# A change to a kernel

A Trainium2 kernel in raw Bass. Each change is traced through the code before it is run; then its result is given, and at the end why.

## The inputs

From the reference program:

~~~python
kernel_name = 'mk_perceiver_d2_seqx_r4_6d7c9e'
~~~

The reference program's inputs, by name, type and shape:

~~~text
x: float32 [1, 128, 256]
ctx_1024: float32 [1, 12544, 256]
mask_BxSxS2_ff1: float32 [1, 128, 12544]
L0_xattn_Wq: float32 [256, 256]
L0_xattn_bq: float32 [256]
L0_xattn_Wk: float32 [256, 256]
L0_xattn_bk: float32 [256]
L0_xattn_Wv: float32 [256, 256]
L0_xattn_bv: float32 [256]
L0_attn_ln1_w: float32 [256]
L0_attn_ln1_b: float32 [256]
L0_attn_q_w: float32 [64, 256]
L0_attn_q_b: float32 [64]
L0_attn_k_w: float32 [64, 256]
L0_attn_k_b: float32 [64]
L0_attn_v_w: float32 [256, 256]
L0_attn_v_b: float32 [256]
L0_attn_o_w: float32 [256, 256]
L0_attn_o_b: float32 [256]
L0_attn_ln2_w: float32 [256]
L0_attn_ln2_b: float32 [256]
L0_attn_f1_w: float32 [1024, 256]
L0_attn_f1_b: float32 [1024]
L0_attn_f2_w: float32 [256, 1024]
L0_attn_f2_b: float32 [256]
L0_ffn_w_gate: float32 [1024, 256]
L0_ffn_w_up: float32 [1024, 256]
L0_ffn_w_down: float32 [256, 1024]
L1_xattn_Wq: float32 [256, 256]
L1_xattn_bq: float32 [256]
L1_xattn_Wk: float32 [256, 256]
L1_xattn_bk: float32 [256]
L1_xattn_Wv: float32 [256, 256]
L1_xattn_bv: float32 [256]
L1_xattn_Wo: float32 [256, 256]
L1_xattn_bo: float32 [256]
L1_attn_time_decay: float32 [256]
L1_attn_time_first: float32 [256]
L1_attn_time_mix: float32 [256]
L1_attn_combined_mix: float32 [256]
L1_attn_Wk: float32 [256, 256]
L1_attn_Wv: float32 [256, 256]
L1_attn_Wr: float32 [256, 256]
L1_attn_Wo: float32 [256, 256]
L1_ffn_w1: float32 [1024, 256]
L1_ffn_conv_w: float32 [1024, 1, 3]
L1_ffn_conv_b: float32 [1024]
L1_ffn_w2: float32 [256, 1024]
~~~

## The kernel

This version passes the check below. Parts that the changes do not touch are left out, as marked.

~~~python
from contextlib import ExitStack
import concourse.bass as bass
from concourse import mybir
ALU = mybir.AluOpType
ACT = mybir.ActivationFunctionType
F32 = mybir.dt.float32
BF16 = mybir.dt.bfloat16
AX_X = mybir.AxisListType.X
P = 128
D = 256
DC = D // P
H = 16
HD = D // H
# ... lines 14 to 26 left out
ROUND = 12582912.0
MASK_SCALE = 1e-4
# ... lines 29 to 32 left out
def perceiver(nc, a, out):
    with ExitStack() as ctx:
        def sb(name, shape, dt=F32):
            return ctx.enter_context(nc.sbuf_tensor(name, shape, dt))
        signals = {}
        def sig(name):
            if name not in signals:
                signals[name] = ctx.enter_context(nc.semaphore(name))
            return signals[name]
        ps_scores = ctx.enter_context(nc.psum_tensor("ps_scores", [P, 4, 512], F32))
        ps_max = ctx.enter_context(nc.psum_tensor("ps_max", [P, 2, 512], F32))
        ps_proj = ctx.enter_context(nc.psum_tensor("ps_proj", [P, 512], F32))
        ps_out = ctx.enter_context(nc.psum_tensor("ps_out", [P, 512], F32))
# ... lines 46 to 51 left out
        values = [sb(f"values{b}", [P, GT, H, VW]) for b in range(2)]
# ... lines 53 to 56 left out
        tile_max = sb("tile_max", [P, H, 2])
        block_max = sb("block_max", [P, H])
        max_wide = [sb(f"max_wide{b}", [P, 4, 4, 32], BF16) for b in range(2)]
        max_rows = [sb(f"max_rows{b}", [P, 4 * P], BF16) for b in range(2)]
        max_step = [sb(f"max_step{b}", [P, H]) for b in range(2)]
        decay = [sb(f"decay{b}", [P, H]) for b in range(2)]
        out_t = sb("out_t", [P, 512])
        acc = sb("acc", [P, H, HD + 1])
        rden = sb("rden", [P, H])
        ident = sb("ident", [P, P])
        ident16 = sb("ident16", [P, P], BF16)
# ... lines 68 to 81 left out
        small = sb("small", [P, 96])
# ... lines 83 to 105 left out
        dd, ee = cut(masks, [4 * DC * P, 4 * DC * P])
        hp, hc, hs = [three(x, FC) for x in cut(masks, [FC * (P + 2), FC * P, FC * P])]
        hq, hqt = [x.bitcast(BF16) for x in cut(room_t, [FF // 2, FF // 2])]
        b_f1, conv_w, conv_b = small[:, 0:8], small[:, 8:32].rearrange("p (c w) -> p c w", c=FC), small[:, 32:40]
        t_decay, t_first, t_mix, c_mix = (small[:, 40 + 2 * n:42 + 2 * n] for n in range(4))
# ... lines 111 to 117 stand in the diff
            at = 2 * FF * n if n < 3 else 4 * DC * D + 2 * FF * (n - 3)
            return room_w[:, at:at + 2 * FF]
        PIECE = 512
        PIECES = 2 * FF // PIECE
        TERN_AT = (1, 2, 5, 7)
# ... lines 123 to 127 left out
        def run_max(m):
            return max_wide[m % 2][:, :, :, 0:1].rearrange("p (c z) g o -> p c g (z o)", c=DC)
# ... lines 130 to 145 left out
        def maxima_of(m):
            return H * halves(m)
# ... lines 148 to 151 left out
        def half_cols(m, half):
            return slice(HALF * half, HALF * half + width(m))
        def is_split(m):
            return m in (NG, NG + 1)
        def stage(m, t=0):
            return m + max(0, min(m - NG, 2)) + int(is_split(m) and t >= SPLIT)
        def in_stage(m, t):
            return t - SPLIT if is_split(m) and t >= SPLIT else t
        def block_of(s):
            m = s - max(0, min((s - NG + 1) // 2, 2))
            return m, is_split(m) and stage(m) == s
# ... lines 163 to 169 left out
        def chained(m, t):
# ... lines 171 to 174 left out
            return stage(m + 1) if t == (CHAIN_AT if size(m + 1) == GT else LONE_FROM) else None
        def rowed(m, t):
            return stage(m, SPLIT) if is_split(m) and t == SPLIT - 1 else stage(m + 1) if t == ROWS_AT and m % NG + 1 < NG else None
        def lone(m, t):
            return m % NG == NG - 1 or m % NG == NG - 2 and t >= LONE_FROM
        def lone_at(m, t):
            return t - LONE_FROM if m % NG == NG - 2 else GT - LONE_FROM + t
        def spare(m, t):
            return lone(m, t) and lone_at(m, t) > 0
        def scores_in(m, t, half):
            if lone(m, t) and t % 2 and half == 0:
                return ps_max[:, :, :]
            return ps_scores[:, 2 * half:2 * half + 2, :]
        def pair_bank(i):
            return (ps_scores[:, 0:2, :], ps_scores[:, 2:4, :], ps_max[:, :, :])[i % 3]
# ... lines 190 to 194 left out
        def sums_turned_in(m, t):
            return in_stage(m, t) == SUMS_AT and stage(m, t) > STAGES_OF[m // NG][0]
# ... lines 197 to 199 left out
        CHAIN_AT, ROWS_AT = 6, 7
        def count_at(m, t):
            l, n = divmod(m, NG)
            own, now, ahead = (0, 0, 0), (0, 0, 0), (0, 0, 0)
            if m == NG:
                own = ((2, 2, 2), (2, 2, 2), (2, 2, 0))[t] if t < SPLIT - 1 else own
# ... lines 206 to 212 stand in the diff
                now = ((2, 0, 2), (2, 0, 2), (2, 0, 0))[t] if t < 3 else now
            elif n + 1 < NG and t <= CHAIN_AT:
                now = (2, 0, 2 if t < CHAIN_AT else 0)
            if n + 2 < NG and m != NG:
# ... lines 217 to 231 stand in the diff
                            upto = min(at + count[k], maxima_of(to)) if count[k] else at
                            here += [(to, j) for j in range(at, upto)]
                            if count[k]:
                                done[to] = upto
                        swapped = k == 0 and len(here) == 2 and (m == 0 or m >= NG and sum(count[1] for count in counts) == 2)
                        two = m > 0 and k == 0 and len(here) == 2 and not swapped
                        for i, (to, j) in enumerate(here):
                            if i == 0 and two or i == 1 and swapped:
# ... lines 240 to 245 stand in the diff
            assert all(done[m] == maxima_of(m) for m in range(NG * l, NG * (l + 1))), done
        KEYS_AT = {0: 0, 2: 1, 4: 2, 6: 3}
        VALUES_AT = {1: 0, 3: 1, 5: 2, 7: 3}
        def tiles_of(u):
            return slice(2 * u, 2 * u + 2)
        LATE_SUMS_AT, LATE_AT = (BLOCKS - 2, 3), (BLOCKS - 2, 5)
# ... lines 252 to 257 stand in the diff
            return (ps_max[:, 0, :], ps_max[:, 1, :], ps_proj)[MAX_BANK[m, j]]
        FIRST = [("k", 0, j, ("k_copied", j + 1)) for j in range(4)]
        FIRST += [("v", 0, u, ("v_copied", u + 1)) for u in range(4)]
        FIRST += [("k", 1, j, ("k_copied", 4 + j + 1)) for j in range(4)]
# ... lines 262 to 276 left out
        def beside_bank(u):
            return (ps_out, ps_proj)[u % 2]
        def hidden_bank(half):
            return (ps_max[:, 0, :], ps_scores[:, 0, :])[half].bitcast(BF16)[:, 0:512]
        def between_bank(u):
            return (ps_max[:, 1, :], ps_out)[u % 2]
# ... lines 283 to 286 left out
        def tap_bank(c):
            return (ps_scores[:, 0, 0:P], ps_scores[:, 1, 0:P], ps_max[:, 0, 0:P], ps_max[:, 1, 0:P])[c % 4]
# ... lines 289 to 291 left out
        def _(sp):
            def need(name, value):
                if value > 0:
                    sp.wait_ge(sig(name), value)
            def row(dst, name, n, said):
                sp.dma_start(dst, a[name].rearrange("(o n) -> o n", o=1).to_broadcast([P, n])).then_inc(sig(said), 16)
            def col(dst, name):
                sp.dma_start(dst, a[name]).then_inc(sig("consts"), 16)
            def load_ctx(m):
                need("v_ready", values0(m - 2))
                need("k_ready", keys0(m - 2))
                first = GT * (m % NG)
                sp.dma_start(ctx_t[m % 3][:, 0:size(m), :, :], a["ctx_t"][:, first:first + size(m)]).then_inc(sig(f"ctx_loaded{m % 3}"), 16)
            def load_first_ctx(half):
                at = slice(4 * half, 4 * (half + 1))
                sp.dma_start(ctx_t[0][:, at, :, :], a["ctx_t"][:, at]).then_inc(sig(f"first_ctx{half}"), 16)
            def load_mask_n(m):
                need("max_free", maxima0(m - 1))
                first = GT * m
                sp.dma_start(three(mask_n[m % 2], GT)[:, 0:size(m), :], a["mask_n"][:, first:first + size(m)]).then_inc(sig(f"mask_n_loaded{m % 2}"), 16)
            def load_mask_t(m):
                need("scores_biased", tile0(m - 1))
                need("bias_added", 2 * tile0(m - 1))
# ... lines 315 to 382 left out
        def _(pool):
            def need(name, value):
                if value > 0:
                    pool.wait_ge(sig(name), value)
            nc.gpsimd.memset(ident[:, :], 0.0).then_inc(sig("pool_fill"), 1)
            nc.gpsimd.memset(ident16[:, :], 0.0).then_inc(sig("pool_fill"), 1)
# ... lines 389 to 395 left out
            for b in range(2):
                nc.gpsimd.memset(max_wide[b][:, :, :, :], 0.0).then_inc(sig("wide_filled"), 1)
# ... lines 398 to 408 left out
            def ternary(i):
# ... lines 410 to 416 left out
                if step == 0:
                    ins = nc.gpsimd.tensor_scalar(w, w, w_scale[:, n:n + 1], -1.0, ALU.mult, ALU.max)
                elif step == 1:
                    ins = nc.gpsimd.tensor_scalar(w, w, 1.0, ROUND, ALU.min, ALU.add)
                else:
                    ins = nc.gpsimd.tensor_scalar(tern[n][:, cols], w, ROUND, None, ALU.subtract)
                ins.then_inc(sig("tern_rounded"), 1)
# ... lines 424 to 437 left out
            def max_change(m):
                pool.wait_ge(sig("max_chain"), 2 * m + 2)
# ... lines 440 to 446 left out
            for half in range(2):
                cols = slice(HALF * half, HALF * (half + 1))
# ... lines 449 to 454 left out
            for m in range(BLOCKS):
# ... lines 456 to 460 left out
                for t in range(size(m)):
                    if l == 0 and not lone(m, t):
                        add_bias(m, t)
                    if in_stage(m, t) == 0 and stage(m, t) > STAGES_OF[l][0]:
                        decay_sums(stage(m, t) - 1)
# ... lines 466 to 473 left out
                    if TAPS_AT <= m < TAPS_AT + FC // 2 and t in (1, 3, 5):
# ... lines 475 to 478 left out
                        nc.gpsimd.tensor_scalar(tap(c, k), ident[:, :], conv_w[:, c, k:k + 1], None, ALU.mult).then_inc(sig("taps"), 1)
                    if l == 0 and n + 1 < NG and t in (4, 6) and t // 5 < halves(m + 1):
                        bias(m + 1, t // 5)
                if n == NG - 1:
                    decay_sums(stage(m, size(m) - 1))
# ... lines 484 to 505 left out
        def _(act):
            def need(name, value):
                if value > 0:
                    act.wait_ge(sig(name), value)
            def ln_root(k):
                act.wait_ge(sig("ln_var"), k + 1 - int(k > 1))
                nc.scalar.activation(stat[:, 9:10], stat[:, 7:8], ACT.Sqrt, bias=ln_eps).then_inc(sig("ln_std"), 1)
            def ln_root_twice(k):
                act.wait_ge(sig("ln_var"), k + 1)
                nc.scalar.activation(stat[:, 31:32], stat[:, 7:8], ACT.Sqrt, bias=ln_eps2, scale=1.0 + LN_EPS).then_inc(sig("ln_std"), 1)
                nc.scalar.activation(stat[:, 9:10], stat[:, 7:8], ACT.Sqrt, bias=ln_eps).then_inc(sig("ln_std"), 1)
# ... lines 517 to 519 left out
            def turned(k, src, dst):
                act.wait_ge(sig("turned"), k + 1)
                nc.scalar.copy(dst, src).then_inc(sig("turned_copied"), 1)
            def turned_scaled(k, w, b):
# ... lines 524 to 526 left out
                nc.scalar.activation(xn_t[:, 1, :], ps_max[:, 0, P:2 * P], ACT.Identity, scale=w[:, 1:2] if w is not None else 1.0,
# ... lines 528 to 532 left out
            def keys_out(m, j, bank=ps_proj):
# ... lines 534 to 538 left out
                nc.scalar.activation(k_full[m % 3][:, oc, half_cols(m, half)], bank[:, 0:width(m)], ACT.Identity,
                                     bias=bk[m // NG][:, oc:oc + 1]).then_inc(sig("k_copied"), 1)
            def values_out(m, u, bank=ps_proj):
                act.wait_ge(sig("v_ready"), values0(m) + u + 1)
                at = tiles_of(u)
                if m > 1:
                    act.wait_ge(sig("pv_done"), tile0(m - 2) + min(at.stop, size(m - 2)))
                nc.scalar.copy(values[m % 2][:, at, :, 0:HD],
                               bank[:, 0:D * (at.stop - at.start)].rearrange("p (t h d) -> p t h d", h=H, d=HD)).then_inc(sig("v_copied"), 1)
            def max_out(m):
# ... lines 549 to 559 stand in the diff
                nc.scalar.copy(out_t[:, :], ps_out[:, :]).then_inc(sig("sums_copied"), 1)
            def copy_second(T):
                act.wait_ge(sig("scores_ready"), 2 * T + 2)
                need("pv_done", T - 1)
                for k in range(2):
                    nc.scalar.copy(prob(T, 1)[:, 512 * k:512 * (k + 1)], ps_scores[:, 2 + k, :]).then_inc(sig("scores_copied"), 1)
            def exp_in_place(m, t, half):
                T = tile0(m) + t
                if lone(m, t):
# ... lines 569 to 572 left out
            def exp_scores(m, t, half):
                T = tile0(m) + t
                act.wait_ge(sig("scores_ready"), 2 * T + half + 1)
                need("pv_done", T - 1)
                nc.scalar.activation(prob(T, half), scores_in(m, t, half).rearrange("p a n -> p (a n)"), ACT.Exp).then_inc(sig(f"exp_done{half}"), 1)
            def stage_sums(m, t):
                if in_stage(m, t) == 0 and stage(m, t) > STAGES_OF[m // NG][0]:
                    sums_out(stage(m, t) - 1)
            def lent_out(m, t):
# ... lines 582 to 588 stand in the diff
                if values_at(m, t):
                    values_out(*values_at(m, t))
            def between_out(*units):
                for u in units:
                    what, m, j = BETWEEN[u]
                    (keys_out if what == "k" else values_out)(m, j, between_bank(u))
            for l in range(2):
# ... lines 596 to 598 left out
                turned(4 * l, ps_max[:, 0, 0:D], xn_t[:, :, :].rearrange("p c t -> p (c t)"))
# ... lines 600 to 602 left out
                nc.scalar.activation(q_high[:, :, :, :].rearrange("p c z q -> p (c z q)"), ps_max[:, 1, :], ACT.Identity,
                                     scale=1.0 if l else MASK_SCALE).then_inc(sig("q_copied"), 1)
                nc.scalar.copy(q_pad[:, :, :].rearrange("p c n -> p (c n)"), ps_max[:, 1, :]).then_inc(sig("q_copied"), 1)
# ... lines 606 to 619 left out
                rows_out(NG * l)
# ... lines 621 to 623 left out
                for n in range(NG):
                    m = NG * l + n
                    for t in range(size(m)):
                        T = tile0(m) + t
                        if l == 0 and lone(m, t):
                            stage_sums(m, t)
                            exp_in_place(m, t, 1)
                            exp_in_place(m, t, 0)
                            lent_out(m, t)
                            projected(m, t)
                        elif l == 0:
                            copy_second(T)
# ... lines 636 to 643 stand in the diff
                            exp_scores(m, t, int(lone(m, t)))
                            exp_scores(m, t, 1 - int(lone(m, t)))
                            lent_out(m, t)
                            projected(m, t)
                        if rowed(m, t):
                            max_out(rowed(m, t))
                sums_out(STAGES_OF[l][1] - 1)
                if l == 0:
# ... lines 652 to 660 left out
                    nc.scalar.copy(feat_t[0:FEAT, :], ps_max[0:FEAT, 0, 0:D]).then_inc(sig("feat_t_ready"), 1)
                    between_out(3)
                    turned(2, ps_max[:, 0, 0:D], xn_t[:, :, :].rearrange("p c t -> p (c t)"))
# ... lines 664 to 668 left out
                    for c in range(FC):
                        act.wait_ge(sig("f1_ready"), 4 * (c // 4) + 4)
                        nc.scalar.activation(three(gelu, FC)[:, c, :], ps_scores[:, c // 4, 128 * (c % 4):128 * (c % 4) + 128],
# ... lines 672 to 679 left out
                    nc.scalar.copy(bigt.bitcast(BF16)[:, 0:D], ps_max[:, 0, :].bitcast(BF16)[:, 0:D]).then_inc(sig("xq_ready"), 1)
                    for half in range(2):
                        act.wait_ge(sig("gate_ready"), half + 1)
                        act.wait_ge(sig("scales_made"), 2)
                        nc.scalar.activation(gelu[:, 512 * half:512 * (half + 1)], ps_scores[:, half, :], ACT.Silu,
                                             scale=stat[:, 20:21]).then_inc(sig("silu_ready"), 1)
                    between_out(9, 10, 11)
                    for half in range(2):
                        act.wait_ge(sig("hq_turned"), half + 1)
                        nc.scalar.copy(bigt.bitcast(BF16)[:, 512 * half:512 * (half + 1)], hidden_bank(half)).then_inc(sig("hq_ready"), 1)
# ... lines 690 to 692 left out
            nc.scalar.copy(three(rt)[:, :, 1:P + 1], ps_max[:, 1, 0:D].rearrange("p (c t) -> p c t", c=DC)).then_inc(sig("turned_copied"), 1)
# ... lines 694 to 698 left out
            nc.scalar.activation(num, ps_scores[:, 2, 0:D], ACT.Exp, scale=-1.0).then_inc(sig("r_exp"), 1)
# ... lines 700 to 706 left out
            nc.scalar.copy(xn_t[:, :, :].rearrange("p c t -> p (c t)").bitcast(BF16)[:, 0:D], ps_max[:, 0, :].bitcast(BF16)[:, 0:D]).then_inc(sig("gq_ready"), 1)
# ... lines 708 to 721 left out
            for half in range(2):
                act.wait_ge(sig("sq_turned"), half + 1)
                nc.scalar.copy(hqt[:, 512 * half:512 * (half + 1)], ps_max[:, half, :].bitcast(BF16)[:, 0:512]).then_inc(sig("sq_ready"), 1)
        @block.vector
        def _(dve):
            links = [0]
            def link(ins):
                links[0] += 1
                ins.then_inc(sig("dve_link"), 1)
                dve.wait_ge(sig("dve_link"), links[0])
            def note(ins):
                links[0] += 1
                ins.then_inc(sig("dve_link"), 1)
            def out_(ins, name, value=1):
                ins.then_inc(sig(name), 1)
                dve.wait_ge(sig(name), value)
            def need(name, value):
                if value > 0:
                    dve.wait_ge(sig(name), value)
            v = nc.vector
            def ln(k, src, dst, then):
# ... lines 743 to 746 left out
                ins = v.tensor_scalar(dst, src, stat[:, 6:7], stat[:, 10:11], ALU.subtract, ALU.mult)
                if then:
                    out_(ins, then[0], then[1])
                else:
                    link(ins)
            def scaled(k, w, b):
                dve.wait_ge(sig("turned"), k)
                v.tensor_scalar(xn_t[:, 0, :], ps_scores[:, 3, 0:P], w[:, 0:1] if w is not None else 1.0, b[:, 0:1], ALU.mult, ALU.add).then_inc(sig("first_scaled"), 1)
            def ln_quant(k, src, dst, wn, at, name):
                link(v.bn_stats(stat[:, 0:6], src))
                ins = v.bn_aggr(stat[:, 6:8], stat[:, 0:6])
                ins.then_inc(sig("ln_var"), 1)
# ... lines 759 to 769 left out
                for n, w in enumerate(wn):
                    v.tensor_scalar(stat[:, at + n:at + n + 1], stat[:, 33:34], w_inv[:, w:w + 1], None, ALU.mult).then_inc(sig("scales_made"), 1)
# ... lines 772 to 776 left out
            def quant_halves(src, dst, w, at, arrived, name):
# ... lines 778 to 784 left out
                for half in range(2):
                    cols = slice(512 * half, 512 * (half + 1))
                    rounded(src(half), tmp_big(FF)[:, cols], dst[:, cols]).then_inc(sig(name), 1)
                note(v.tensor_scalar(stat[:, at:at + 1], stat[:, 13:14], 1.0 / 127.0, w_inv[:, w:w + 1], ALU.mult, ALU.mult))
# ... lines 789 to 791 left out
            def maximum(m, j):
                c, half, zz, g = max_of(m, j)
                h, J = 8 * c + 2 * g + zz, maxima0(m) + j
                if j == 0:
                    need("max_chain", 2 * stage(m))
                dve.wait_ge(sig("max_ready"), J + 1)
                if m < NG:
                    if j == 0:
                        dve.wait_ge(sig(f"mask_n_loaded{m % 2}"), m // 2 * 16 + 16)
                    need("max_free", J - 1)
                    ins = v.tensor_tensor_reduce(unread[:, j % 2, 0:width(m)], max_bank(m, j)[:, 0:width(m)], mask_n[m % 2][:, half_cols(m, half)],
                                                 1.0, -3e38, ALU.add, ALU.max, tile_max[:, h, half:half + 1])
                else:
                    ins = v.tensor_reduce(tile_max[:, h, half:half + 1], max_bank(m, j)[:, 0:width(m)], AX_X, ALU.max)
                ins.then_inc(sig("max_free"), 1)
            def pair_maximum(m, i):
                c, half, zz, g = max_of(m, 2 * i)
                if i == 0:
                    need("max_chain", 2 * stage(m))
                dve.wait_ge(sig("max_ready"), maxima0(m) + 2 * i + 2)
                v.tensor_reduce(tile_max[:, :, half].rearrange("p (c g z) -> p c g z", c=DC, z=2)[:, c, g:g + 2, zz],
                                pair_bank(i)[:, :, 0:HALF], AX_X, ALU.max).then_inc(sig("max_free"), 2)
            def chain(m):
                c = sig("max_chain")
                of, first = block_of(m)
                one = first or halves(of) == 1
                dve.wait_ge(sig("max_free"), maxima0(of) + (H if one else 2 * H))
# ... lines 819 to 825 stand in the diff
                    dve.wait_ge(sig("wide_filled"), 2)
                need("max_turned", m - 1)
                need("max_changes", m)
                v.tensor_tensor(run_max(m), by_head(block_max), run_max(m - 1), ALU.max).then_inc(c, 1)
                dve.wait_ge(c, 2 * m + 2)
            def weight_scales(sums, cols, ready):
# ... lines 832 to 834 left out
                out_(v.tensor_copy(w_inv[:, cols], w_mean[:, cols]), "w_scaled", 1 + cols.start // 3)
# ... lines 836 to 844 left out
            def add_sums(m, bank=ps_proj):
                dve.wait_ge(sig("acc_decayed"), m + 1)
                dve.wait_ge(sig("sums_turned"), m + 1)
                v.tensor_tensor(acc[:, :, :], acc[:, :, :], bank[:, :].rearrange("p (h w) -> p h w", h=H)[:, :, 0:HD + 1],
                                ALU.add).then_inc(sig("acc_added"), 1)
            def bias_first(m, t):
# ... lines 851 to 854 left out
                need("pv_done", T - 1)
                v.tensor_tensor(prob(T, 0).rearrange("p (h q) -> p h q", h=8),
                                ps_scores[:, 0:2, :].rearrange("p a (h q) -> p (a h) q", q=P),
                                three(mask_t[m % 2], GT)[:, t, :].unsqueeze(1).to_broadcast([P, 8, P]),
                                ALU.add).then_inc(sig("scores_biased"), 1)
            def bias_last(m, t):
                T = tile0(m) + t
                dve.wait_ge(sig("bias_t"), 2 * m + 1 + (t >= 4))
                need("pv_done", T - 1)
                for half in (1, 0):
                    dve.wait_ge(sig("scores_ready"), 2 * T + 1 + half)
                    v.tensor_tensor(prob(T, half).rearrange("p (h q) -> p h q", h=8),
                                    scores_in(m, t, half).rearrange("p a (h q) -> p (a h) q", q=P),
                                    three(mask_t[m % 2], GT)[:, t, :].unsqueeze(1).to_broadcast([P, 8, P]),
                                    ALU.add).then_inc(sig("last_biased"), 1)
# ... lines 870 to 875 stand in the diff
            for l in range(2):
                x_in = xs[l]
                ln(5 * l, x_in[:, :], xn[:, :], ("xn_ready", l + 1))
                link(v.memset(qz, 0.0))
# ... lines 880 to 884 left out
                for zz in range(2):
                    def of_half(x):
                        return x.rearrange("p (e z d) -> p e z d", z=2, d=HD)[:, :, zz, :]
                    if l == 0:
                        ins = v.tensor_scalar(qz5[:, zz, :, zz, :], of_half(qf), HD ** -0.5, None, ALU.mult)
                    else:
                        ins = v.scalar_tensor_tensor(out=qz5[:, zz, :, zz, :], in0=of_half(ps_proj[:, 0:D]), scalar=HD ** -0.5,
                                                     in1=of_half(bq[1][:, :]), op0=ALU.mult, op1=ALU.add)
                    ins.then_inc(sig("qz_ready"), 1)
# ... lines 894 to 896 left out
                if l == 0:
                    for j in range(2 * H):
                        maximum(0, j)
                else:
                    for i in range(H // 2):
                        pair_maximum(NG, i)
                chain(NG * l)
                for n in range(NG):
                    m = NG * l + n
                    for t in range(size(m)):
                        behind_scores, behind_weighing, ahead = MAXIMA[m, t]
# ... lines 908 to 919 stand in the diff
                            dve.wait_ge(sig("consts"), 16 * 10)
                            dve.wait_ge(sig("vectors"), 16 * 5 * DC)
                            note(v.tensor_tensor(xs[0][:, :], xs[0][:, :], bv[:, :], ALU.add))
                            dve.wait_ge(sig("q_bias1"), 16)
# ... lines 924 to 926 left out
                        if (m, t) == LATE_AT:
                            weight_scales(ps_proj[:, 0:2], slice(3, 5), "late_w_sums")
# ... lines 929 to 932 left out
                        if (m, t) == (0, WEIGHTS_AT):
                            weight_scales(ps_scores[:, 0, 0:3], slice(0, 3), "w_sums")
# ... lines 935 to 938 left out
                add_sums(STAGES_OF[l][1] - 1)
                dve.wait_ge(sig("acc_added"), STAGES_OF[l][1])
                link(v.reciprocal(rden[:, :], acc[:, :, HD]))
                ins = v.tensor_tensor(hd(xn[:, :] if l else probs[:, 1, 0:D]), acc[:, :, 0:HD], rden[:, :].unsqueeze(2).to_broadcast([P, H, HD]), ALU.mult)
                if l == 1:
                    out_(ins, "ov_ready")
                else:
                    link(ins)
                if l == 0:
# ... lines 948 to 983 left out
                    def gated(half):
                        cols = slice(512 * half, 512 * (half + 1))
                        dve.wait_ge(sig("gate_ready"), 3 + half)
                        dve.wait_ge(sig("silu_ready"), 1 + half)
                        link(v.scalar_tensor_tensor(out=big[:, cols], in0=ps_scores[:, 2 + half, :], scalar=stat[:, 21:22],
# ... lines 989 to 1010 left out
            for c in range(DC):
                now, before, after = r3[:, c, 1:P + 1], r3[:, c, 0:P], r3[:, c, 2:P + 2]
                if c == 0:
                    link(v.tensor_scalar(xm3[:, c, :], now, t_mix[:, c:c + 1], None, ALU.mult))
# ... lines 1015 to 1017 left out
                ins = v.scalar_tensor_tensor(out=xm3[:, c, :], in0=(before, after)[c], scalar=c_mix[:, c:c + 1], in1=xm3[:, c, :],
                                             op0=ALU.mult, op1=ALU.add)
                ins.then_inc(sig("xm_ready"), 1)
            dve.wait_ge(sig("krv_ready"), 1)
            out_(v.tensor_scalar(kk, ps_scores[:, 0, 0:D], 60.0, None, ALU.min), "k_min")
# ... lines 1023 to 1063 left out
            for half in range(2):
                dve.wait_ge(sig("w1_ready"), half + 1)
                v.tensor_tensor(hp[:, 4 * half:4 * half + 4, 1:P + 1], ps_scores[:, half, :].rearrange("p (c t) -> p c t", t=P),
                                step_row.unsqueeze(1).to_broadcast([P, 4, P]), ALU.mult).then_inc(sig("hidden_ready"), 1)
# ... lines 1068 to 1078 left out
            quant_halves(lambda half: ps_scores[:, 2 + half, :], hq, 4, 26, turned_back, "sq_made")
# ... lines 1080 to 1083 left out
        def _(pe):
            mm, tr = nc.tensor.matmul, nc.tensor.transpose
            def need(name, value):
                if value > 0:
                    pe.wait_ge(sig(name), value)
            def turn(src, dst):
                for c in range(DC):
                    last = tr(dst[:, P * c:P * (c + 1)], src[:, P * c:P * (c + 1)], ident[:, :])
                return last
            def turn_apart(src):
                for c in range(DC):
                    last = tr((ps_scores[:, 3, 0:P], ps_max[:, 0, P:2 * P])[c], src[:, P * c:P * (c + 1)], ident[:, :])
                return last
            def project(dst, w, src=xn_t):
                for c in range(DC):
                    last = mm(dst, src[:, c, :], w[:, c, :], start=(c == 0), stop=(c == DC - 1))
# ... lines 1100 to 1102 left out
            def values_whole(m, u, bank):
# ... lines 1104 to 1107 left out
                for t in range(at.start, at.stop):
                    for c in range(DC):
                        last = mm(bank[:, D * (t - at.start):D * (t - at.start + 1)], ctx_t[m % 3][:, t, c, :], wv[l][:, c, :],
                                  start=(c == 0), stop=(c == DC - 1))
                last.then_inc(sig("v_ready"), 1)
            def keys_whole(m, j, bank):
# ... lines 1114 to 1117 left out
                for c in range(DC):
                    last = mm(bank[:, 0:HALF], wk[l][:, c, P * oc:P * (oc + 1)], ctx_t[m % 3][:, 4 * half:4 * half + 4, c, :],
                              start=(c == 0), stop=(c == DC - 1))
                last.then_inc(sig("k_ready"), 1)
            def values_in(m, u, bank=ps_proj):
# ... lines 1123 to 1127 left out
                for t in range(at.start, at.stop):
                    for c in range(DC):
                        for g in range(4):
                            keys = slice(32 * g, 32 * (g + 1))
                            last = mm(bank[32 * g:32 * (g + 1), D * (t - at.start):D * (t - at.start + 1)], ctx_t[m % 3][:, t, c, keys],
                                      wv[l][:, c, :], start=(c == 0), stop=(c == DC - 1))
                last.then_inc(sig("v_ready"), 1)
            def keys_in(m, j, bank=ps_proj):
# ... lines 1136 to 1142 left out
                for c in range(DC):
                    for g in range(4):
                        dims = slice(P * oc + 32 * g, P * oc + 32 * (g + 1))
                        last = mm(bank[32 * g:32 * (g + 1), 0:width(m)], wk[l][:, c, dims], ctx_t[m % 3][:, 4 * half:min(4 * half + 4, size(m)), c, :],
                                  start=(c == 0), stop=(c == DC - 1))
                last.then_inc(sig("k_ready"), 1)
            def product(m, j, bank):
                c, half, zz, g = max_of(m, j)
                rows = slice(32 * g, 32 * (g + 1))
                mm(bank[:, 0:width(m)], q_high[rows, c, zz, :],
                   k_high[m % 2][rows, c, half_cols(m, half)], start=True, stop=True).then_inc(sig("max_ready"), 1)
            def maximum(m, j):
                J = maxima0(m) + j
                if m == 0 and j in (0, H // 2):
                    pe.wait_ge(sig("first_high"), 1 + j // (H // 2))
                elif j == 0 or max_of(m, j)[0] > max_of(m, j - 1)[0]:
                    pe.wait_ge(sig("k_high"), 2 * m + max_of(m, j)[0])
                if m == 0 and j == 2:
                    pe.wait_ge(sig("q_copied"), 2)
                if m == 0:
                    need("max_free", J - 3)
                elif MAX_BANK[m, j] == 2:
# ... lines 1165 to 1170 stand in the diff
                    pe.wait_ge(sig("k_high"), 2 * m + 1)
                if i == 2:
                    pe.wait_ge(sig("q_copied"), 4)
                need("max_free", maxima0(m) + 2 * (i - 2))
                for k in range(2):
                    product(m, 2 * i + k, pair_bank(i)[:, k, :])
            def scores(m, t):
                T = tile0(m) + t
                if in_stage(m, t) == 0:
                    pe.wait_ge(sig("max_copied"), stage(m, t) + 1)
# ... lines 1181 to 1184 left out
                if spare(m, t):
                    pe.wait_ge(sig("max_free"), maxima0(NG * (m // NG + 1)))
                if m < NG and spare(m, t):
                    pe.wait_ge(sig("last_biased"), 2 * lone_at(m, t) - 1)
                elif m < NG:
                    need("scores_biased", T)
                    need("scores_copied", 2 * T)
# ... lines 1192 to 1195 left out
                for g in range(4):
                    rows = slice(32 * g, 32 * (g + 1))
                    mm(banks[g], minus16[rows, :], max_rows[stage(m, t) % 2][rows, :], start=True, stop=True)
                for c in range(DC):
                    for g in range(4):
                        rows = slice(32 * g, 32 * (g + 1))
                        last = mm(banks[g][:, D * c:D * (c + 1)], k_full[m % 3][rows, c, P * t:P * (t + 1)],
                                  q_pad[rows, c, :], start=False, stop=True, skip_group_check=True)
                        if c == DC - 1 and g % 2 == 1:
                            last.then_inc(sig("scores_ready"), 1)
            def weigh(m, t):
# ... lines 1207 to 1211 left out
                if in_stage(m, t) == 0:
                    need("sums_copied", stage(m, t))
                first = int(lone(m, t))
                for half in (first, 1 - first):
                    if half == first or m < NG or lone(m, t):
                        pe.wait_ge(sig(f"exp_done{half}"), T + 1)
                    for j, h in enumerate(HEADS[half]):
                        g, c, o = h % 4, h // 4, place(h)
                        last = mm(ps_out[VW * g:VW * (g + 1), P * c:P * (c + 1)], values[m % 2][:, t, h, :],
                                  prob(T, half)[:, P * o:P * (o + 1)], start=(in_stage(m, t) == 0 and half == first and j < 4), stop=ends_stage(m, t),
                                  skip_group_check=True)
                    if m < NG and lone(m, t) and half == first:
                        proj_free(None)
                        mm(ps_proj[0:32, 0:P], ident[:, 0:32], ident[:, :], start=True, stop=True)
                last.then_inc(sig("pv_done"), 1)
            def turn_sums(m, bank=ps_proj):
                pe.wait_ge(sig("sums_copied"), m + 1)
# ... lines 1229 to 1234 stand in the diff
                    last = tr(bank[:, :].bitcast(BF16)[:, P * r:P * (r + 1)], max_wide[m % 2][:, r, :, :].rearrange("p g w -> p (g w)"), ident16[:, :])
                last.then_inc(sig("max_turned"), 1)
            read_by = [None]
            def proj_free(then):
                if read_by[0]:
                    pe.wait_ge(sig(read_by[0][0]), read_by[0][1])
                read_by[0] = then
            def lent(m, t):
                if m < NG and lone(m, t):
                    pe.wait_ge(sig("last_biased"), 2 * lone_at(m, t) + 2)
                else:
# ... lines 1246 to 1253 stand in the diff
                    keys_in(k, j)
                if values_at(m, t):
                    k, u = values_at(m, t)
                    proj_free(("v_copied", values0(k) + u + 1))
                    values_in(k, u)
# ... lines 1259 to 1275 left out
            def idle_products(n, bank=ps_out):
                for _ in range(n):
                    mm(bank[:, 0:D], ident[:, :], wq[0][:, 0, :], start=True, stop=True)
            def idents(n):
                for _ in range(n):
                    mm(ps_out[:, 0:P], ident[:, :], ident[:, :], start=True, stop=True)
            pe.wait_ge(sig("idents"), 3)
            idents(4)
            for l in range(2):
                pe.wait_ge(sig("xn_ready"), l + 1)
                turn(xn, ps_max[:, 0, :]).then_inc(sig("turned"), 1)
# ... lines 1287 to 1291 left out
                if l == 1:
                    idle_products(1, ps_scores[:, 1, :])
# ... lines 1294 to 1299 left out
                for zz in range(2):
                    for c in range(DC):
                        last = tr(ps_max[:, 1, P * (2 * c + zz):P * (2 * c + zz + 1)], qz[:, D * zz + P * c:D * zz + P * (c + 1)], ident[:, :])
# ... lines 1303 to 1311 left out
                if l == 0:
                    for j in range(2 * H):
# ... lines 1314 to 1317 left out
                else:
                    for i in range(H // 2):
# ... lines 1320 to 1323 left out
                read_by[0] = ("max_copied", NG * l + 1)
                if l == 1:
                    idle_products(1, ps_proj)
                turn_max(NG * l)
# ... lines 1328 to 1331 left out
                for n in range(NG):
                    m = NG * l + n
                    for t in range(size(m)):
                        scores(m, t)
# ... lines 1336 to 1349 stand in the diff
                            pe.wait_ge(sig("abs_sums"), 3)
                            mm(lent(m, t)[:, 0:3], ones[:, :], w_sum[:, 0:3], start=True, stop=True).then_inc(sig("w_sums"), 1)
                        if (m, t) == LATE_AT:
# ... lines 1353 to 1365 stand in the diff
                if l == 1:
                    idle_products(1, ps_max[:, 1, :])
                turn_sums(STAGES_OF[l][1] - 1)
                if l == 1:
                    idle_products(1, ps_max[:, 1, :])
                if l == 0:
                    between_in(0, 1, 2)
                pe.wait_ge(sig("acc_added"), STAGES_OF[l][1])
                if l == 0:
# ... lines 1375 to 1382 left out
                    for n in range(2):
                        last = tr(ps_max[0:FEAT, 0, P * n:P * (n + 1)], feat[:, FEAT * n:FEAT * (n + 1)], ident[:, :])
                    last.then_inc(sig("feat_turned"), 1)
                    pe.wait_ge(sig("feat_t_ready"), 1)
                    mm(ps_proj[:, 0:P], feat_t[0:FEAT, P:2 * P], feat_t[0:FEAT, 0:P], start=True, stop=True).then_inc(sig("att_ready"), 1)
                    pe.wait_ge(sig("att_masked"), 1)
                    pe.wait_ge(sig("v_one"), 1)
                    mm(ps_proj[:, 0:D + 1], att, vone[:, 0:D + 1], start=True, stop=True).then_inc(sig("num_ready"), 1)
                    between_in(4)
                    pe.wait_ge(sig("lin_ready"), 1)
                    turn(tmp, ps_max[:, 0, :]).then_inc(sig("turned"), 1)
# ... lines 1394 to 1401 left out
                    for c in range(FC):
                        for k in range(DC):
                            last = mm(ps_scores[:, c // 4, P * (c % 4):P * (c % 4 + 1)], w_f1[:, k, P * c:P * (c + 1)], xn_t[:, k, :],
                                      start=(k == 0), stop=(k == DC - 1))
                        last.then_inc(sig("f1_ready"), 1)
                    for c in range(FC):
                        pe.wait_ge(sig("gelu_ready"), c + 1)
                        last = mm(ps_proj[:, 0:D], three(gelu, FC)[:, c, :], w_f2[:, c, :], start=(c == 0), stop=(c == FC - 1))
# ... lines 1410 to 1413 left out
                    for c in range(DC):
                        last = tr(ps_max[:, 0, :].bitcast(BF16)[:, P * c:P * (c + 1)], xq[:, P * c:P * (c + 1)], ident16[:, :])
# ... lines 1416 to 1419 left out
                    for n in range(2):
                        for half in range(2):
                            for k in range(DC):
                                last = mm(ps_scores[:, 2 * n + half, :], xqt[:, P * k:P * (k + 1)],
# ... lines 1424 to 1427 left out
                    for half in range(2):
                        pe.wait_ge(sig("hq_made"), half + 1)
                        for c in range(4):
                            at = 512 * half + P * c
                            last = tr(hidden_bank(half)[:, P * c:P * (c + 1)], xq[:, at:at + P], ident16[:, :])
                        last.then_inc(sig("hq_turned"), 1)
                    for c in range(FC):
                        pe.wait_ge(sig("hq_ready"), c // 4 + 1)
                        last = mm(ps_proj[:, 0:D], bigt.bitcast(BF16)[:, P * c:P * (c + 1)], tern[2][:, D * c:D * (c + 1)],
# ... lines 1437 to 1447 left out
            turn(xn, ps_max[:, 1, :]).then_inc(sig("turned"), 1)
# ... lines 1449 to 1451 left out
            for n in (0, 2, 1):
                for o in range(DC):
                    for c in range(DC):
                        last = mm(ps_scores[:, n, P * o:P * (o + 1)], w_kvro[:, n, c, P * o:P * (o + 1)],
# ... lines 1456 to 1459 left out
            mm(ps_proj[:, 0:D], three(num)[:, 0, :], w_kvro[:, 3, 0, :], start=True, stop=False)
            pe.wait_ge(sig("wkv_ready"), 1)
            mm(ps_proj[:, 0:D], three(num)[:, 1, :], w_kvro[:, 3, 1, :], start=False, stop=True).then_inc(sig("rwkv_ready"), 1)
            idle_products(7)
            pe.wait_ge(sig("gq_made"), 1)
            for c in range(DC):
                last = tr(ps_max[:, 0, :].bitcast(BF16)[:, P * c:P * (c + 1)], hq[:, P * c:P * (c + 1)], ident16[:, :])
            last.then_inc(sig("gq_turned"), 1)
            pe.wait_ge(sig("scales_made"), 3)
            tr(ps_proj[:, 0:P], stat[:, 24:25].to_broadcast([P, P]), ident[:, :]).then_inc(sig("step_rows"), 1)
# ... lines 1470 to 1551 left out
~~~

## The check

Each version is built for the chip and then run in the instruction-level simulator with its race detector on. The run must end, and the outputs must be finite and agree with the reference within bounds. A version can fail by a data race, a semaphore race, a deadlock, NaN or inf, wrong values, a read of memory that it has not written, or a refusal by the build. The simulator fills memory that was never written with NaN and refuses most reads of bytes that still belong to an earlier tile.

## Change 1, to the kernel above

~~~diff
--- before.py
+++ after.py
@@ -111,7 +111,7 @@
         one_mix, decay_t, first_t = (small[:, 48 + 2 * n:50 + 2 * n] for n in range(3))
         w_sum, w_mean, w_scale = small[:, 56:61], small[:, 61:66], small[:, 66:71]
         ln1_w, ln1_b, ln2_w, ln2_b, bv_t = (small[:, 80 + 2 * n:82 + 2 * n] for n in range(5))
-        w_inv, ln_eps, ln_eps2 = small[:, 71:76], small[:, 77:78], small[:, 78:79]
+        w_inv, ln_eps, ln_eps2, mask_shift = small[:, 71:76], small[:, 77:78], small[:, 78:79], small[:, 79:80]
         step_row = probs[:, 2, 0:P]
         W_NAMES = ["L0_ffn_w_gate", "L0_ffn_w_up", "L0_ffn_w_down", "L1_ffn_w1", "L1_ffn_w2"]
         def w_stage(n):
@@ -206,7 +206,7 @@
                 now = ((0, 0, 0), (0, 0, 0), (0, 0, 2), (2, 2, 2), (2, 2, 2), (2, 0, 2), (2, 2, 2), (2, 2, 2))[t]
             elif m == NG + 1:
                 own = (2, 0, 0) if t == 0 else own
-                now = ((0, 0, 2), (2, 2, 2), (2, 2, 2), (2, 2, 2), (2, 2, 2), (2, 0, 2), (2, 0, 0), (0, 0, 0))[t]
+                now = ((0, 2, 2), (2, 0, 2), (2, 2, 2), (2, 0, 2), (2, 2, 2), (2, 0, 2), (2, 2, 0), (0, 0, 0))[t]
             elif m == 0:
                 now = (2, 2, 2) if t < 3 else (2, 0, 2) if t < CHAIN_AT else (2, 0, 0) if t == CHAIN_AT else now
             elif n + 1 < NG and size(m + 1) < GT:
@@ -217,15 +217,26 @@
                 ahead = (0, 0, 2) if t == CHAIN_AT else (2, 0, 2) if t > CHAIN_AT else ahead
             return own, now, ahead
         MAXIMA, MAX_BANK, MAX_AFTER = {}, {}, {}
+        TURN_BANK, TURN_AFTER, BEHIND_TURN = {}, {}, {}
+        def turns_in(m, t):
+            if sums_turned_in(m, t):
+                return "acc_added", stage(m, t)
+            if rowed(m, t):
+                return "max_copied", rowed(m, t) + 1
+            return None
         for l in range(2):
             done = {NG * l: (2 * H, H)[l]}
             read = {bank: maxima0(NG * l) + (2 * H, H)[l] for bank in range(2)}
-            turn_of = 0
+            turn_of, turned_here = 0, {}
             for m in range(NG * l, NG * (l + 1)):
                 for t in range(size(m)):
                     counts = count_at(m, t)
                     MAXIMA[m, t] = []
                     for k in range(3):
+                        if k == 1 and turns_in(m, t) and not lone(m, t):
+                            TURN_BANK[m, t], TURN_AFTER[m, t] = turn_of, read[turn_of]
+                            turned_here[turn_of] = turns_in(m, t)
+                            turn_of = 1 - turn_of
                         here = []
                         for to, count in zip((m, m + 1, m + 2), counts):
                             at = done.get(to, 0)
@@ -240,6 +251,7 @@
                                 MAX_BANK[to, j] = 2
                             else:
                                 MAX_BANK[to, j], MAX_AFTER[to, j] = turn_of, read[turn_of]
+                                BEHIND_TURN[to, j] = turned_here.pop(turn_of, None)
                                 read[turn_of] = maxima0(to) + j + 1
                                 turn_of = 1 - turn_of
                         MAXIMA[m, t].append(here)
@@ -252,6 +264,8 @@
         BIAS_AT = 3
         def first_bank(u):
             return (ps_scores[:, 2, :], ps_scores[:, 3, :], ps_out)[u % 3]
+        def turn_bank(m, t):
+            return ps_proj[:, :] if lone(m, t) else ps_max[:, TURN_BANK[m, t], :]
         def max_bank(m, j):
             if m == 0:
                 return (ps_max[:, j % 2, :], ps_scores[:, j % 2, :])[1 - j // 2 % 2]
@@ -549,11 +563,11 @@
                 act.wait_ge(sig("max_changes"), m + 1)
                 need("acc_decayed", m - 1)
                 nc.scalar.activation(decay[m % 2][:, :], max_step[m % 2][:, :], ACT.Exp).then_inc(sig("decay_ready"), 1)
-            def rows_out(m, bank=ps_proj):
+            def rows_out(m, bank=ps_proj[:, :].bitcast(BF16)[:, 0:4 * P]):
                 act.wait_ge(sig("max_turned"), m + 1)
                 if m > 1:
                     act.wait_ge(sig("scores_ready"), 2 * tiles_to(m - 2))
-                nc.scalar.copy(max_rows[m % 2][:, :], bank[:, :].bitcast(BF16)[:, 0:4 * P]).then_inc(sig("max_copied"), 1)
+                nc.scalar.copy(max_rows[m % 2][:, :], bank).then_inc(sig("max_copied"), 1)
             def sums_out(m):
                 act.wait_ge(sig("pv_done"), tiles_to(m))
                 need("sums_turned", m)
@@ -582,7 +596,7 @@
                 if m >= NG:
                     stage_sums(m, t)
                 if rowed(m, t):
-                    rows_out(rowed(m, t), ps_scores[:, 0, :])
+                    rows_out(rowed(m, t), turn_bank(m, t))
             def projected(m, t):
                 if keys_at(m, t):
                     keys_out(*keys_at(m, t))
@@ -636,8 +650,8 @@
                             if T == 0:
                                 abs_sum(2)
                             stage_sums(m, t)
+                            lent_out(m, t)
                             exp_in_place(m, t, 0)
-                            lent_out(m, t)
                             projected(m, t)
                             exp_in_place(m, t, 1)
                         else:
@@ -819,7 +833,8 @@
                 ins = v.tensor_reduce(block_max[:, :], tile_max[:, :, 0:1] if one else tile_max[:, :, :], AX_X, ALU.max)
                 if m < NG:
                     link(ins)
-                    ins = v.tensor_scalar(block_max[:, :], block_max[:, :], 1 / MASK_SCALE, -1 / MASK_SCALE, ALU.mult, ALU.add)
+                    ins = v.scalar_tensor_tensor(out=block_max[:, :], in0=block_max[:, :], scalar=1 / MASK_SCALE,
+                                                 in1=mask_shift.to_broadcast([P, H]), op0=ALU.mult, op1=ALU.add)
                 ins.then_inc(c, 1)
                 dve.wait_ge(c, 2 * m + 1)
                 if m < 2:
@@ -870,6 +885,7 @@
             out_(v.memset(ones[:, :], 1.0), "ones_set")
             link(v.memset(minus16[:, :], -1.0))
             link(v.memset(ln_eps, LN_EPS))
+            link(v.memset(mask_shift, -1 / MASK_SCALE))
             link(v.memset(ln_eps2, LN_EPS * LN_EPS))
             dve.wait_ge(sig("x_loaded"), 16)
             hd = lambda t: t.rearrange("p (h d) -> p h d", h=H)
@@ -908,12 +924,12 @@
                         early = before_mask(m, t, len(behind_scores))
                         for k, j in behind_scores[:early]:
                             maximum(k, j)
-                        if sums_turned_in(m, t):
-                            add_sums(stage(m, t) - 1, ps_out)
                         if l == 0 and lone(m, t):
                             bias_last(m, t)
                         elif l == 0:
                             bias_first(m, t)
+                        if sums_turned_in(m, t):
+                            add_sums(stage(m, t) - 1, turn_bank(m, t))
                         for k, j in behind_scores[early:]:
                             maximum(k, j)
                         if (m, t) == (BIAS_AT, 2):
@@ -1165,6 +1181,8 @@
                     proj_free(("max_free", J + 1))
                 else:
                     pe.wait_ge(sig("max_free"), MAX_AFTER[m, j])
+                    if BEHIND_TURN[m, j]:
+                        need(*BEHIND_TURN[m, j])
                 product(m, j, max_bank(m, j))
             def pair_maximum(m, i):
                 if i == 0:
@@ -1229,6 +1247,31 @@
                 for c in range(4):
                     last = tr(bank[:, P * c:P * (c + 1)], out_t[:, P * c:P * (c + 1)], ident[:, :])
                 last.then_inc(sig("sums_turned"), 1)
+            def sums_in_quarters(m, bank):
+                pe.wait_ge(sig("sums_copied"), m + 1)
+                for c in range(4):
+                    for g in range(4):
+                        rows = slice(32 * g, 32 * (g + 1))
+                        last = mm(bank[rows, P * c:P * (c + 1)], out_t[:, P * c + 32 * g:P * c + 32 * (g + 1)], ident[:, :], start=True, stop=True)
+                last.then_inc(sig("sums_turned"), 1)
+            def max_in_quarters(m, bank):
+                pe.wait_ge(sig("max_chain"), 2 * m + 2)
+                for r in range(4):
+                    for g in range(4):
+                        rows = slice(32 * g, 32 * (g + 1))
+                        last = mm(bank[rows, P * r:P * (r + 1)], max_wide[m % 2][:, r, g, :], ident16[:, :], start=True, stop=True)
+                last.then_inc(sig("max_turned"), 1)
+            def turns(m, t):
+                if not turns_in(m, t):
+                    return
+                if lone(m, t):
+                    proj_free(turns_in(m, t))
+                else:
+                    pe.wait_ge(sig("max_free"), TURN_AFTER[m, t])
+                if sums_turned_in(m, t):
+                    sums_in_quarters(stage(m, t) - 1, turn_bank(m, t))
+                else:
+                    max_in_quarters(rowed(m, t), turn_bank(m, t))
             def turn_max(m, bank=ps_proj):
                 pe.wait_ge(sig("max_chain"), 2 * m + 2)
                 for r in range(4):
@@ -1246,8 +1289,6 @@
                     pe.wait_ge(sig("scores_biased" if m < NG else "exp_done0"), tile0(m) + t + 1)
                 return ps_scores[:, 0, :]
             def projections(m, t):
-                if rowed(m, t):
-                    turn_max(rowed(m, t), lent(m, t))
                 if keys_at(m, t):
                     k, j = keys_at(m, t)
                     proj_free(("k_copied", keys0(k) + j + 1))
@@ -1336,14 +1377,11 @@
                         behind_scores, behind_weighing, ahead = MAXIMA[m, t]
                         for k, j in behind_scores:
                             maximum(k, j)
-                        if sums_turned_in(m, t):
-                            turn_sums(stage(m, t) - 1, ps_out)
-                            projections(m, t)
-                            pe.wait_ge(sig("acc_added"), stage(m, t))
                         if t > 0:
                             weigh(m, t - 1)
                         elif n > 0:
                             weigh(m - 1, size(m - 1) - 1)
+                        turns(m, t)
                         for k, j in behind_weighing:
                             maximum(k, j)
                         if (m, t) == (0, WEIGHTS_AT):
@@ -1353,13 +1391,13 @@
                             proj_free(("w_scaled", 2))
                             pe.wait_ge(sig("late_sums"), 2)
                             mm(ps_proj[:, 0:2], ones[:, :], w_sum[:, 3:5], start=True, stop=True).then_inc(sig("late_w_sums"), 1)
-                        if not sums_turned_in(m, t):
-                            projections(m, t)
+                        projections(m, t)
                         if (m, t) == (NG, 0):
                             idle_products(1)
                         for k, j in ahead:
                             maximum(k, j)
                 if l == 0:
+                    proj_free(None)
                     idle_products(2, ps_proj)
                 weigh(NG * l + NG - 1, size(NG - 1) - 1)
                 proj_free(("acc_added", STAGES_OF[l][1]))
~~~

### Trace

1. Hunks in order.
- `mask_shift = small[:, 79:80]` is a new name.
- The block NG+1 count row is changed.
- New tables `TURN_BANK`, `TURN_AFTER`, `BEHIND_TURN` and helper `turns_in` are built.
- `turn_bank` picks `ps_proj` for lone tiles, else a `ps_max` bank.
- `rows_out` takes a ready AP, and `lent_out` passes `turn_bank`.
- ACT, layer 0: `lent_out` moves before `exp_in_place(m, t, 0)`.
- DVE `chain`: `scalar_tensor_tensor` with `mask_shift`, plus its memset.
- DVE: `add_sums` moves behind the bias and reads `turn_bank`.
- PE: `maximum` gains a `BEHIND_TURN` wait. `sums_in_quarters`, `max_in_quarters` and `turns` are new.
- PE: the turn out of `projections` and the sums turn with its `acc_added` wait are removed. `turns` follows `weigh`, and `proj_free(None)` precedes the idle products.

2. `mask_shift`. Column 79 lies between `ln_eps2` (78) and `ln1_w` (80), inside 96 columns. The printed slices 56:76, 77, 78 and 80:90 miss it. `link(v.memset(mask_shift, -1 / MASK_SCALE))` completes before any chain on the same queue. The operands are two SBUF inputs at partition 0, and `to_broadcast([P, H])` has a zero step in the free dimension. The value is x·10000 − 10000 as before, and `link(ins)` orders the reduce before it.

3. Count row for NG+1. Old sums: 2+6+6+6+6+4+2+0 = 32. New: 4+4+6+4+6+4+4+0 = 32. The own 2 at t=0 complete block NG: 0+0+2+6+6+4+6+6 = 30, plus 2 = 32. The last maxima of NG+2 are now at t=6 in columns 0 and 1. Is that in time for the chain at `CHAIN_AT` = 6? The ordinary rows also have `(2, 0, 0)` at t=6, but column 1 is new there. Block NG's stage likewise ends with `(2, 2, 0)` at t=2, and block NG+1's row needs the chain after behind-weighing. The chain call is in lines 924-938, left out, behind the printed scores part. The done assertion balances.

4. Does the new arithmetic equal the transposes? `max_in_quarters` uses lhsT `max_wide[m % 2][:, r, g, :]` [128,32] and rhs `ident16` [128,128]. The output is [32,128] at rows 32g and columns 128r, so row 32g+w holds `max_wide[:, r, g, w]`, the same place as the transpose of `p (g w)`. Output is fp32 in a 512-column bank, and `rows_out` copies 512 fp32 values to 512 bf16 values that are exact. `wide_filled` covers the zero columns. `sums_in_quarters` puts `out_t` column 128c+32g+i at row 32g+i, again identical. Start partitions 0/32/64/96 with 32 columns match `values_in`. Each matmul has start and stop. Per the Trainium skill's PSUM page, `first_mm` clears only bits in its bank and quadrant, so earlier columns keep their data.

5. Is the turned bank free? PE waits `max_free >= TURN_AFTER[m, t]`. The turn is planned at k == 1, after the behind-scores maxima. With two of these, one is put in bank 2 (`ps_proj`), the other in `ps_max` bank b, and `turn_of` flips. The turn takes 1−b, whose last maximum belongs to an earlier tile. The swapped case also spends exactly one turn.

6. Can DVE deadlock? It now runs `maximum` for `[:early]`, bias, `add_sums`, then `[early:]`. `add_sums` waits `sums_turned`. PE reaches the turn after `weigh(m, t-1)` and a `max_free` value from an earlier tile (step 5), so it never needs `[early:]`. `before_mask` is left out, but any value works. `weigh(m, t-1)` needs `exp_done` of the previous tile, and what bias DVE adds there is earlier on its queue. Bias t needs scores t, issued before.

7. Is the turned bank kept until it is read? The next maximum in it carries `BEHIND_TURN`, either `acc_added >= stage` or `max_copied >= rowed+1`. Could a second turn land there with no maximum between? In an ordinary block the t=1 turn is followed by `(2, 0, 2)` column 2: two maxima, both banks, so it is popped. The t=7 turn is followed by `ahead` column 2, again two. NG t=3 has two in column 1 and two in column 2, and NG t=5 has two in column 2. NG+1 t=3 and t=5 are now `(2, 0, 2)`, followed by two. For block NG−2, t=1 is followed by two and t=7 is lone, thus in `ps_proj`. `SUMS_AT` is left out; the old order, a turn in `ps_out` before weighing in-stage tile 0, is consistent with 1.

8. Rowed split tile NG, t=3: the turn now stands before behind-weighing. Does `max_chain` come earlier on DVE? Own maxima are (2,2,2),(2,2,2),(2,2,0) = 16 over t=0..2, which finish before t=3. The chain can then be due at t=2. `chained` for a split is in lines 171-174, left out. For ordinary blocks the chain is at 6 and rows at 7, and column 1 at t=7 is zero. No printed cycle appears.

9. Lone tiles. `proj_free(turns_in(m, t))` waits for the former reader and registers `acc_added` or `max_copied`. In layer 0 the next `weigh` calls `proj_free(None)` before its small matmul. DVE has `bias_last` then `add_sums`, neither needing that later weigh. ACT does its exps of scores already issued, then `rows_out`, then `projected`. The spare scores in `ps_max` wait for all maxima, which on DVE follow the sums read at t=1.

10. The removed `acc_added` wait guarded `ps_out`, where the turn stood. Now `ps_out` is read only by `sums_out`, and weigh at in-stage 0 has `need("sums_copied", stage(m, t))`. `out_t` is rewritten only after `need("sums_turned", m)`. `max_wide` is rewritten after `need("max_turned", m - 1)`.

11. ACT reorder. `rows_out` waits `max_turned`, and PE gives that without `exp_done0` of tile t, since only `weigh(m, t-1)` precedes it. `max_rows` reuse still waits for `scores_ready` of stage m−2. The new `proj_free(None)` waits for the last reader of `ps_proj`, here DVE's `add_sums` through `acc_added`; that closes the idle products.

12. Weighing. The riskiest access is the turn into a `ps_max` bank between maxima; `TURN_AFTER` closes it in front and `need(*BEHIND_TURN[m, j])` behind. The remaining doubt is the unseen chain position against the earlier turn at NG t=3. The printed lines forecast a pass.

Verdict before the run: it passes the check (chance of passing: 80 in 100).

### Result

The version deadlocked.

~~~text
DeadlockException: Deadlock detected!
simulate(): machine quiescent with 9 timeline(s) still parked — deadlock:
  Core 0: DVE waits for an instruction of its own.
  Core 0: DVE is stuck at I-5379 (EventSemaphore, just before kernel.py:819): max_chain (Sem144) is 32 and must be >= 34. DVE I-5384 (TensorReduce, kernel.py:833) would add 1, but comes 3 instructions after this wait, on the same engine; 23 more instructions would add to it.
  Core 0: PE is stuck at I-12927 (Matmult, kernel.py:1168): max_free (Sem115) is 464 and must be >= 465. DVE I-5380 (TensorReduce, kernel.py:819) would add 1, but comes 1 instruction after I-5379, where DVE is stuck; 335 more instructions would add to it.
  Core 0: PL is stuck at I-940 (EventSemaphore, just before kernel.py:455): max_chain (Sem144) is 32 and must be >= 34. DVE I-5384 (TensorReduce, kernel.py:833) would add 1, but comes 3 instructions after I-5379, where DVE is stuck; 23 more instructions would add to it.
  Core 0: ACT is stuck at I-2438 (EventSemaphore, just before kernel.py:591): scores_ready (Sem175) is 214 and must be >= 215. PE I-12941 (Matmult, kernel.py:1220) would add 1, but comes 12 instructions after I-12927, where PE is stuck; 177 more instructions would add to it.
  Core 0: SP is stuck at I-212 (EventSemaphore, just before kernel.py:318): v_ready (Sem117) is 57 and must be >= 61. PE I-13003 (Matmult, kernel.py:1148) would add 1, but comes 67 instructions after I-12927, where PE is stuck; 40 more instructions would add to it.
~~~

## Trying a fix

DVE stops before the `tensor_reduce` of `maximum(m, 0)`, whose `need("max_chain", 2 * stage(m))` asks 34, so stage 17; 32 means that chain 16 has not begun. Its reduce is the third instruction after the wait, likely behind two maxima. The counts fit block NG+2 at tile (NG+1, 0). Block NG+1 gets 30 maxima in row NG and its last 2 from `own` in column 0. The new `(0, 2, 2)` then puts two maxima of NG+2 in column 1, likely before the second chain of NG+1; the old `(0, 0, 2)` began in `ahead`, after it. PE, needing `max_free` 465 of DVE, stops too. The repair here starts NG+2 in column 2 and still totals 32. The two maxima return to column 1 of t=1, their old place; `max_chain` still protects `tile_max`.

~~~diff
--- before.py
+++ after.py
@@ -207,5 +207,5 @@
             elif m == NG + 1:
                 own = (2, 0, 0) if t == 0 else own
-                now = ((0, 2, 2), (2, 0, 2), (2, 2, 2), (2, 0, 2), (2, 2, 2), (2, 0, 2), (2, 2, 0), (0, 0, 0))[t]
+                now = ((0, 0, 2), (2, 2, 2), (2, 2, 2), (2, 0, 2), (2, 2, 2), (2, 0, 2), (2, 2, 0), (0, 0, 0))[t]
             elif m == 0:
                 now = (2, 2, 2) if t < 3 else (2, 0, 2) if t < CHAIN_AT else (2, 0, 0) if t == CHAIN_AT else now
~~~

The row sums to 2+6+6+4+6+4+4+0 = 32, so the assertion holds, and the first maximum of NG+2 follows chain 16. At t=1 a turn of sums would now be followed by two maxima in column 1; the one in its bank waits for `acc_added`, which DVE gives earlier. The pair at t=6 stays before the next chain if that chain sits likewise behind column 1. Later tiles of layer 1 have not run and may hide another fault. Chance of passing: 84 in 100.

The patched version passed the check.

The passing run confirms that block NG+2 may begin in column 2 of t=0, and that the chain at t=6 follows its column-1 pair in time; both placements were guesses at left-out lines. The patch cures the fault and adds no wait. It gives up two entries of the new row, at t=0 and t=1; the rest of the change stands, though no run tested its hunks alone. The patched version was not run on a chip.

## Why change 1 failed

The deciding rule, from the code and the message, is that an in-order queue cannot wait for its own later increment. Before the change the row for `NG + 1` began with `(0, 0, 2)`, so the first maximum of the next block stood behind the chain that it waits for. A chip would hang as well: the Trainium skill calls VectorE's queue strict FIFO.

The trace in hindsight. The forecast of a pass was wrong at step 3. It checked that both rows sum to 32 and asked about timing only for t=6, passing over the new 2 in column 1 at t=0. It also said that `own` completes block NG; at `m == NG + 1` it completes block NG+1. Step 8 tested the chain order for tile NG, t=3, and step 12 left the doubt there. Step 6 looked for a DVE deadlock only through `add_sums`. Step 10 said too broadly that only `sums_out` reads `ps_out`: `between_out(3)` also copies from it, behind the block loop, and this played no part in the failure.

`need("max_chain", 2 * stage(m))` at j=0 was never set against the new row. The chain call is left out, but printed rows suggest its place. Block NG ends its own maxima with `(2, 2, 0)` at t=2 and starts the next block with `(0, 0, 2)`. At `CHAIN_AT` the new row has `(2, 2, 0)`, with `ahead` `(0, 0, 2)`. Both fit a chain after column 1 and before column 2. The patched version keeps that order at t=0.

To carry over. When a schedule table moves the first item of a block to an earlier slot, check that item's own wait against the position of the signalling instruction on the same in-order queue; a balanced total does not show this.
